# A change to a kernel

A Trainium2 kernel in raw Bass. Each change is traced through the code before it is run; then its result is given, and at the end why.

## The inputs

From the reference program:

~~~python
kernel_name = 'mk_macaron_d1_jaxref_r8_01b902'
~~~

The reference program's inputs, by name, type and shape:

~~~text
L0_attn_x: float32 [1, 1024, 256]
L0_attn_ln1_g: float32 [256]
L0_attn_ln1_b: float32 [256]
L0_attn_ln2_g: float32 [256]
L0_attn_ln2_b: float32 [256]
L0_attn_tm_g: float32 [256]
L0_attn_tm_b: float32 [256]
L0_attn_time_decay: float32 [256]
L0_attn_time_first: float32 [256]
L0_attn_Wk: float32 [256, 256]
L0_attn_Wv: float32 [256, 256]
L0_attn_Wr: float32 [256, 256]
L0_attn_Wo: float32 [256, 256]
L0_attn_bo: float32 [256]
L0_attn_cm_g: float32 [256]
L0_attn_cm_b: float32 [256]
L0_attn_Wck: float32 [256, 1024]
L0_attn_Wcv: float32 [1024, 256]
L0_attn_Wcr: float32 [256, 256]
L0_ffn_norm1_w: float32 [256]
L0_ffn_norm2_w: float32 [256]
L0_ffn_wq: float32 [256, 2048]
L0_ffn_wk: float32 [256, 512]
L0_ffn_wv: float32 [256, 512]
L0_ffn_wo: float32 [2048, 256]
L0_ffn_gate_w: float32 [256, 8]
L0_ffn_w1: float32 [8, 256, 512]
L0_ffn_w3: float32 [8, 256, 512]
L0_ffn_w2: float32 [8, 512, 256]
~~~

## The kernel

This version passes the check below. Parts that the changes do not touch are left out, as marked.

~~~python
from contextlib import ExitStack
import numpy as np
import concourse.bass as bass
from concourse import mybir
F32 = mybir.dt.float32
F32R = mybir.dt.float32r
BF16 = mybir.dt.bfloat16
F16 = mybir.dt.float16
I32 = mybir.dt.int32
U32 = mybir.dt.uint32
ALU = mybir.AluOpType
ACT = mybir.ActivationFunctionType
AX = mybir.AxisListType
P = 128
T, D = 1024, 256
NT, DC = T // P, D // P
HEADS, KVH, HD = 16, 4, 128
REP = HEADS // KVH
E, F = 8, 512
# ... lines 20 to 23 left out
IC = RI // P
HALF = 512
SCALE = float(1.0 / np.sqrt(HD))
EPS, EPS_RWKV = 1e-5, 1e-12
# ... lines 28 to 30 left out
ROUND = 12582912.0
RES = 0
# ... lines 33 to 38 stand in the diff
def scores_us(w):
    return 3 * sum(max(0.111, 0.006 + 0.00044 * (hi - lo)) for lo, hi in scores_at(w // P - 1)[1])
def group_order(more, opening=False, carry=False):
    steps = {}
    def add(engine, step, us, place, *before):
# ... lines 44 to 91 left out
        before = [(what, *blocks[n - 1][:2]) for what in ("project", "crossed", "straight", "rotated")] if n else [None] * 4
# ... lines 93 to 100 left out
    if opening:
        for t in range(4, NT):
            place = t - 2.5 if t == NT - 1 else 0.1 + 0.25 * (t - 4)
# ... lines 104 to 115 left out
    for step, before in later:
# ... lines 117 to 122 left out
        for step, (engine, us, at, before) in steps.items():
# ... lines 124 to 136 left out
        engine, us, _, _ = steps[step]
# ... lines 138 to 142 left out
EARLY = 2
# ... lines 144 to 155 left out
    found, n, last = {}, 0, [None, None]
# ... lines 157 to 162 left out
_first = [("k", 0)] + [("q0", k) for k in range(REP)]
# ... lines 164 to 166 left out
def opening():
    pe, act, dve, pool = [], [], [], []
    blocks, early = len(_first), len(_first) + REP
    for n in range(blocks):
# ... lines 171 to 186 stand in the diff
        pool += [("times_sines", *_first[n])] if n < blocks else []
        pool += [("qk_low", *_first[n - 2])] if 0 <= n - 2 < blocks and on_pool(n - 2) else []
    return {"PE": pe, "ACT": act, "DVE": dve, "Pool": pool}
FIRST = opening()
# ... lines 191 to 199 left out
def constants():
# ... lines 201 to 203 left out
    rope = np.concatenate([np.concatenate([cos, cos]), np.concatenate([-sin, sin])], axis=1)
    ident = np.eye(P, dtype=np.float32)
    r = np.arange(P)
    mask = np.where(r[None, :] <= r[:, None], 0.0, -BIG).astype(np.float32)
    before = (r[:, None] < r[None, :]).astype(np.float32) / P
# ... lines 209 to 225 left out
def macaron(nc, a, out, scratch):
    rows_dram, y_dram, xsave_dram = scratch
    with ExitStack() as ctx:
        def sb(name, shape, dt=F32, c=ctx):
            return c.enter_context(nc.sbuf_tensor(name, shape, dt))
        def sem(name):
            return ctx.enter_context(nc.semaphore(name))
        ps = ctx.enter_context(nc.psum_tensor("ps", [P, 8, 512], F32))
        h = sb("h", [P, NT, D])
        rope = sb("rope", [P, 2, T])
# ... lines 236 to 256 left out
        probs = sb("probs", [P, 2, REP, T])
# ... lines 258 to 262 left out
        ident = square[:, 0, :]
# ... lines 264 to 269 left out
        cols = sb("cols", [P, 2, 8])
        gate = sb("gate", [P, DC, E])
        place16 = sb("place16", [P, P], F16)
        stats = sb("stats", [P, NT, 6])
        meanvar = sb("meanvar", [P, NT, 2])
        mean = sb("mean", [P, NT])
        var = sb("var", [P, 2, NT])
        std = sb("std", [P, 2, NT])
        rstd = sb("rstd", [P, 2, NT])
# ... lines 279 to 281 left out
        with ExitStack() as phase:
            tokT = sb("tokT", [P, 2, DC, T], F32R, c=phase)
# ... lines 284 to 287 left out
            crossed = sb("crossed", [P, 2, HALF], c=phase)
            probsT = sb("probsT", [P, 3, 2, REP * P], F32R, c=phase)
            attnT = sb("attnT", [P, 2, 2, REP * P], F32R, c=phase)
            w_in = sb("w_in", [P, DC, REP * HD + HD], c=phase)
            with ExitStack() as routing_phase:
# ... lines 293 to 302 stand in the diff
            w1 = experts[:, :, 0:DC * F].rearrange("p e (c n) -> p e c n", c=DC)
            w3 = experts[:, :, DC * F:2 * DC * F].rearrange("p e (c n) -> p e c n", c=DC)
# ... lines 305 to 330 left out
            xT_low = sb("xT_low", [P, DC, 1 + T], F32R, c=phase)
# ... lines 332 to 335 left out
        with ExitStack() as phase:
# ... lines 337 to 347 left out
            kT_high = sb("kT_high", [P, IC, HALF], F32R, c=phase)
            kT_low = sb("kT_low", [P, IC, HALF], F32R, c=phase)
            xT_high = sb("xT_high", [P, DC, 1 + T], F32R, c=phase)
            rg = sb("rg", [P, NT // 2, 2 * D], c=phase)
            decT = sb("decT", [P, NT, D], c=phase)
            sb("values_in_place", [P, 1016], c=phase)
            Wvg = sb("Wvg", [P, DC, D], c=phase)
# ... lines 355 to 367 stand in the diff
            "tokT_high scores_ready max_ready exp_done rowinv_ready pool_step "
            "turn_done probsT_high probsT_low pv_done attnT_high attnT_low squared out_ps out_added "
            "logits_ps routing_ps pick_ready gap_ready gap_exp in_tile marked sources_ps token_ready row_ready "
            "rows_ready rows_stored base_ready x_sum hT_done hT_out rstd_ready gate_ready "
            "xs_turned xsT_high xsT_ready up_done silu_done hid_ready hid_turned hidT_ready down_done ys_ready "
# ... lines 373 to 379 stand in the diff
        added = [sem("added_even"), sem("added_odd")]
        expert_in = [sem(f"expert_in_{e}") for e in range(E)]
        pair_in = [sem(f"pair_in_{n}") for n in range(NT // 2)]
        PAR = [(NS + 1) // 2, NS // 2]
        x_dram = a["L0_attn_x"].rearrange("a (t p) d -> p (a t) d", p=P)
        out_dram = out.rearrange("a (t p) d -> p (a t) d", p=P)
        xsave = xsave_dram.rearrange("(t p) d -> p t d", p=P)
# ... lines 387 to 394 left out
        def column(name):
            return a[name].rearrange("(c p) -> p c", p=P)
        def softmax_n(gg, i, hd):
            if gg % KVH == 0 and i < EARLY:
                return gg * SOFT + (hd * EARLY + i if hd < REP else EARLY * REP)
# ... lines 400 to 406 stand in the diff
                self.users, self.last = slot_users(order)
                self.first = first = order is FIRST
                self.qk0 = 10 * KVH * f + (0 if first else len(_first) + 10 * g + (1 if g else 0))
                self.qk = {}
                for step in order["PE"]:
                    if step[0] == "project":
                        self.qk[step[1:]] = len(self.qk)
            def slot(self, step):
                return self.users[step][0]
            def v_bank(self, t):
                return V_BANK[t] if t < len(V_BANK) else 2 * self.slot(("v", t, 0))
# ... lines 418 to 424 stand in the diff
                return self.qk0 + self.qk[block]
        def out_bank(i, k, order):
            return 6 + (i + k) % 2 if i == NT - 1 and order is ORDERS[False] else 6 + i % 2
        def qk_place(what, k):
            if what in ("k", "kk"):
                return REP * HD, k, keysT[:, :, k * HALF:(k + 1) * HALF]
            half = int(what[1])
            return k * HD, half, queriesT[:, :, k, half * HALF:(half + 1) * HALF]
        block = ctx.enter_context(nc.Block())
# ... lines 434 to 446 stand in the diff
                sp.dma_start(w1[:, e], a["L0_ffn_w1"][e].rearrange("(c p) n -> p c n", p=P)).then_inc(expert_in[e], 16)
                sp.dma_start(w3[:, e], a["L0_ffn_w3"][e].rearrange("(c p) n -> p c n", p=P)).then_inc(expert_in[e], 16)
                sp.dma_start(w2[:, e], a["L0_ffn_w2"][e].rearrange("(c p) n -> p c n", p=P)).then_inc(expert_in[e], 16)
            def attention_weights(f):
                def load(g, first=False):
                    gg = f * KVH + g
                    sp.dma_start(w_in[:, :, 0:REP * HD], wq_d[:, :, bass.ds(g, 1), :]).then_inc(S["qkv_in"], 16)
# ... lines 454 to 459 stand in the diff
                        load_constants()
                    sp.dma_start(wo_in[:], wo_d[:, bass.ds(g, 1), :, :]).then_inc(S["wo_in"], 16)
                if f == 0:
                    load(0, True)
# ... lines 464 to 471 stand in the diff
                    load(g)
            def mixing_weights():
                for n, name in enumerate(("ln1_g", "ln1_b", "ln2_g", "ln2_b", "bo", "time_decay")):
# ... lines 475 to 489 left out
            def moe(f):
                sp.wait_ge(S["projected_qk"], 10 * KVH * (f + 1))
                load_expert(0)
                sp.wait_ge(S["scores_ready"], SOFT * KVH * (f + 1))
                for e in (1, 5, 6, 7):
                    load_expert(e)
                sp.wait_ge(S["pv_done"], NT * KVH * (f + 1))
# ... lines 497 to 500 left out
                sp.dma_start(x, x_dram if f == 0 else xsave).then_inc(S["x_back"], 16)
# ... lines 502 to 506 left out
                for n in range(NT // 2):
                    pair = slice(2 * n, 2 * n + 2)
                    sp.dma_start(x[:, pair, :], y_choices[0, :, pair, :]).then_inc(pair_in[n], 16)
                    sp.dma_start(second[:, pair, :], y_choices[1, :, pair, :]).then_inc(pair_in[n], 16)
            attention_weights(0)
# ... lines 512 to 517 stand in the diff
                sp.dma_start(out_dram[:, 2 * n:2 * n + 2, :], x[:, 2 * n:2 * n + 2, :]).then_inc(S["stored"], 16)
            sp.wait_ge(S["stored"], 16 * (NT // 2))
        @block.gpsimd
        def _(pool):
            def split(g_n, dst, src, arrived, need, signal):
                pool.wait_ge(S[arrived], need * (g_n + 1))
                one = ones[:, 0:1].rearrange("p (a b) -> p a b", a=1).broadcast_to([P, src.shape[1], src.shape[2]])
                pool.tensor_tensor(dst[:, 0], src, one, ALU.mult).then_inc(S[signal], 1)
                pool.wait_ge(S[signal], 2 * g_n + 1)
                pool.tensor_tensor(dst[:, 1], src, dst[:, 0].bitcast(F32), ALU.subtract).then_inc(S[signal], 1)
            def group(f, g, order):
                grp = Group(f, g, order)
                for what, i, k in order["Pool"]:
                    if what == "wo_split":
                        continue
                    if what == "w_split":
                        pool.wait_ge(S["projected_qk"], grp.qk_n(("q1", REP - 1)) + 1)
                        split(grp.gg + 1, w_qkv, w_in[:], "qkv_in", 32, "w_split")
                        continue
                    _, half, dst = qk_place(i, k)
                    n, (direct, across) = grp.qk_n((i, k)), grp.terms((i, k))
                    if what == "qk_low":
                        pool.wait_ge(S["qk_high"], len(_first) * f + grp.qk[i, k] + 1)
                        if grp.qk[i, k] or f:
                            pool.wait_ge(S["qk_ready"], n)
                        pool.tensor_tensor(dst[:, 1], direct, dst[:, 0].bitcast(F32), ALU.subtract
                                           ).then_inc(S["qk_ready"], 1)
                        continue
                    pool.wait_ge(S["cross_ready"], n + 1)
                    if what == "times_sines":
                        pool.tensor_tensor(across, across, rope[:, 1, half * HALF:(half + 1) * HALF], ALU.mult
                                           ).then_inc(S["sines_in"], 1)
                        continue
                    r = n - len(_first) * (f + 1)
                    pool.tensor_tensor(across, across, rope[:, 1, half * HALF:(half + 1) * HALF], ALU.mult
                                       ).then_inc(S["rotated"], 1)
                    pool.wait_ge(S["rotated"], 3 * r + 1)
                    pool.wait_ge(S["straight_ready"], n + 1)
                    pool.tensor_tensor(dst[:, 0], direct, across, ALU.add).then_inc(S["rotated"], 1)
                    pool.wait_ge(S["rotated"], 3 * r + 2)
                    pool.tensor_tensor(direct, direct, across, ALU.add).then_inc(S["rotated"], 1)
                    pool.wait_ge(S["rotated"], 3 * r + 3)
                    pool.tensor_tensor(dst[:, 1], direct, dst[:, 0].bitcast(F32), ALU.subtract).then_inc(S["qk_ready"], 1)
                if order is SECOND or order is ORDERS[True]:
                    if g:
                        pool.wait_ge(S["out_ps"], 2 * NT * grp.gg)
                    else:
                        pool.wait_ge(S["v_done_ps"], NT * (f + 1))
                    split(grp.gg + 1, w_o[(grp.gg + 1) % 2], wo_in[:], "wo_in", 16, "wo_split")
            def first_weights(f):
                pool.wait_ge(S["w_split"], 2 * KVH * f + 1)
                pool.tensor_tensor(w_qkv[:, 1], w_in[:], w_qkv[:, 0].bitcast(F32), ALU.subtract).then_inc(S["w_split"], 1)
            def value_weights(f):
                pool.wait_ge(S["wv_high"], f + 1)
                pool.tensor_tensor(w_v[:, 1], wv_in[:], w_v[:, 0].bitcast(F32), ALU.subtract).then_inc(S["wv_low"], 1)
# ... lines 573 to 586 stand in the diff
                group(f, KVH - 1, ORDERS[False])
# ... lines 588 to 600 left out
            def moe(f):
# ... lines 602 to 610 left out
                        scatter(f, tau - 1)
# ... lines 612 to 620 stand in the diff
            attention(1)
            moe(1)
        @block.scalar
        def _(act):
            n_std = [0]
            def sqrt(k=1):
                n_std[0] += 1
                act.wait_ge(S["var_ready"], n_std[0])
                act.activation(std[:, 0:k, :], var[:, 0:k, :], ACT.Sqrt).then_inc(S["std_ready"], 1)
            def group(f, g, order):
                grp = Group(f, g, order)
                gg = grp.gg
                for what, i, k in order["ACT"]:
                    if what == "crossed":
                        n, (_, across), s = grp.qk_n((i, k)), grp.terms((i, k)), grp.slot(("project", i, k))
                        scale = SCALE if i in ("k", "kk") else 1.0
# ... lines 637 to 642 stand in the diff
                        act.activation(across[64:128, :], ps[0:64, 2 * s, :], ACT.Copy, scale=scale
                                       ).then_inc(S["cross_ready"], 1)
                    if what == "qk_high":
# ... lines 646 to 651 stand in the diff
                    if what == "exp":
# ... lines 653 to 658 stand in the diff
                                       bias=negmax[:, m:m + 1], scale=-1.0, accum_out=rowsum[:, r:r + 1]).then_inc(S["exp_done"], 1)
                    if what == "high":
                        m = turns_before(i) + k
                        act.wait_ge(S["turn_done"], TURNS * gg + m + 1)
                        act.activation(probsT[:, m % 3, 0, :], ps[:, 4 + m % 2, :], ACT.Copy).then_inc(S["probsT_high"], 1)
                    if what == "attn_high":
                        act.wait_ge(S["pv_done"], NT * gg + i + 1)
                        act.activation(attnT[:, i % 2, 0, :], ps[:, 6 + i % 2, :], ACT.Copy).then_inc(S["attnT_high"], 1)
                    if what == "hT_out":
                        act.wait_ge(S["hT_done"], NT * f + i + 1)
                        act.activation(hT[:, i].rearrange("p c n -> p (c n)"), ps[:, i % 3, 0:D], ACT.Copy
                                       ).then_inc(S["hT_out"], 1)
            def first_weights(f):
                act.wait_ge(S["qkv_in"], 32 * (KVH * f + 1))
                act.activation(w_qkv[:, 0], w_in[:], ACT.Copy).then_inc(S["w_split"], 1)
# ... lines 674 to 693 stand in the diff
                    group(f, g, ORDERS[True])
                group(f, KVH - 1, ORDERS[False])
            def split_up(f, tau, k, e):
# ... lines 697 to 699 left out
                block = slice(k * DC * F, (k + 1) * DC * F)
                act.activation(parts13[:, par, 0, block], experts[:, bass.ds(e, 1), block], ACT.Copy
# ... lines 702 to 707 stand in the diff
                                   scale=cols[:, c, N2:N2 + 1]).then_inc(S["xsT_high"], 1)
# ... lines 709 to 712 left out
            def take_hid(f, tau):
                act.wait_ge(S["hid_turned"], NS * f + tau + 1)
                act.activation(hidT[:, tau % 2, :], ps[:, 6, :], ACT.Copy).then_inc(S["hidT_ready"], 1)
            def take_ys(f, tau):
# ... lines 717 to 720 left out
                act.activation(ys[:, par, :], ps[:, 7, 0:D], ACT.Copy).then_inc(S["ys_ready"], 1)
# ... lines 722 to 725 left out
            def moe(f):
                sqrt()
                act.wait_ge(S["rstd_ready"], f + 1)
                for t in range(NT):
                    act.activation(rows_out[:, t, :], h[:, t, :], ACT.Copy, scale=rstd[:, 0, t:t + 1]).then_inc(S["rows_ready"], 1)
# ... lines 731 to 784 left out
            def deviations(level, half, k=1):
                n_std[0] += 1
                cols4 = slice(4 * half, 4 * half + 4)
# ... lines 788 to 804 left out
            def take(half):
                act.wait_ge(S["z_turned"], 1 + half)
                for c in range(DC):
                    act.activation(xT[:, c, 1 + half * HALF:1 + (half + 1) * HALF], ps[:, 4 + 2 * half + c, :], ACT.Identity,
                                   scale=cols[:, c, TMG:TMG + 1], bias=cols[:, c, TMB:TMB + 1]).then_inc(S["xT_taken"], 1)
            def mix_shifted(half):
                place = slice(half * HALF, (half + 1) * HALF)
# ... lines 812 to 817 left out
            def high(half):
                for c in range(DC):
                    place = slice(1 + half * HALF, 1 + (half + 1) * HALF)
# ... lines 821 to 836 left out
            def receptance(n):
# ... lines 838 to 840 left out
                if n >= 4:
                    act.wait_ge(S["cv_used"], n - 3)
                act.activation(rg[:, n % 4, 0:D], ps[:, n % 4, 0:D], ACT.Sigmoid).then_inc(S["cr_sig"], 1)
            def rwkv():
                act.wait_ge(S["small_in"], 16 * 4)
                act.activation(cr_high[:], Wcr[:], ACT.Copy).then_inc(S["wk_high"], 1)
                act.wait_ge(S["xT_edge"], 1)
                act.activation(xT_high[:, :, 0:1], xT[:, :, 0:1], ACT.Copy).then_inc(S["xT_high"], 1)
# ... lines 849 to 883 left out
                first_weights(1)
# ... lines 885 to 898 stand in the diff
        def _(dve):
            steps = [0]
            def link(ins):
                steps[0] += 1
# ... lines 903 to 957 stand in the diff
                dve.wait_ge(S["out_added"], REP * NT * KVH * (f + 1))
            def group(f, g, order):
                grp = Group(f, g, order)
                gg = grp.gg
                for what, i, k in order["DVE"]:
                    if what == "straight":
# ... lines 964 to 966 left out
                        if order is FIRST and grp.qk[i, k] >= 4:
                            dve.wait_ge(S["qk_ready"], n - 3)
                        dve.scalar_tensor_tensor(out=direct, in0=ps[:, 2 * s, :],
                                                 scalar=SCALE if i in ("k", "kk") else 1.0,
                                                 in1=rope[:, 0, half * HALF:(half + 1) * HALF],
                                                 op0=ALU.mult, op1=ALU.mult).then_inc(S["straight_ready"], 1)
                    if what == "qk_sum":
                        n, (direct, across) = grp.qk_n((i, k)), grp.terms((i, k))
                        dve.wait_ge(S["sines_in"], len(_first) * f + grp.qk[i, k] + 1)
                        dve.wait_ge(S["straight_ready"], n + 1)
                        dve.tensor_tensor(direct, direct, across, ALU.add).then_inc(S["qk_sum"], 1)
                    if what == "qk_low":
                        n, (direct, _), (_, _, dst) = grp.qk_n((i, k)), grp.terms((i, k)), qk_place(i, k)
                        dve.wait_ge(S["qk_high"], len(_first) * f + grp.qk[i, k] + 1)
# ... lines 981 to 986 stand in the diff
                                          ).then_inc(S["v_low"], 1)
                    if what == "max":
                        s, w, m = 2 * grp.slot(("scores", i, k)), (i % NT + 1) * P, (i % 2) * REP + k
# ... lines 990 to 995 left out
                    if what == "low":
                        m = turns_before(i) + k
                        dve.wait_ge(S["probsT_high"], TURNS * gg + m + 1)
                        dve.tensor_tensor(probsT[:, m % 3, 1, :], ps[:, 4 + m % 2, :], probsT[:, m % 3, 0, :].bitcast(F32),
                                          ALU.subtract).then_inc(S["probsT_low"], 1)
                    if what == "attn_low":
                        m = (i % 4) * REP
                        dve.wait_ge(S["attnT_high"], NT * gg + i + 1)
                        dve.tensor_tensor(attnT[:, i % 2, 1, :], ps[:, 6 + i % 2, :], attnT[:, i % 2, 0, :].bitcast(F32),
                                          ALU.subtract).then_inc(S["attnT_low"], 1)
                        dve.reciprocal(rowinv[:, m:m + REP], rowsum[:, m:m + REP]).then_inc(S["rowinv_ready"], 1)
                    if what == "added":
# ... lines 1008 to 1010 left out
                        for hd in (2 * k, 2 * k + 1):
                            if hd:
                                dve.wait_ge(S["out_added"], REP * (NT * gg + i) + hd)
                            dve.scalar_tensor_tensor(out=h[:, i % NT, :], in0=ps[:, out_bank(i, k, order), (hd % 2) * D:(hd % 2 + 1) * D],
                                                     scalar=rowinv[:, m + hd:m + hd + 1], in1=h[:, i % NT, :],
                                                     op0=ALU.mult, op1=ALU.add).then_inc(S["out_added"], 1)
# ... lines 1017 to 1114 left out
                dve.tensor_scalar(var[:, 0, :], var[:, 1, :], EPS, None, ALU.add).then_inc(S["var_ready"], 1)
# ... lines 1116 to 1159 left out
            def spread(level, half):
                n_std[0] += 1
                cols4 = slice(4 * half, 4 * half + 4)
# ... lines 1163 to 1168 left out
            def invert(level, half, n, k=1):
                cols4 = slice(4 * half, 4 * half + 4)
                dve.wait_ge(S["std_ready"], n)
                link(dve.reciprocal(inverse_of[:, level, 0:k, cols4], deviation[:, level, 0:k, cols4]))
            def shift(level, half):
                cols4 = slice(4 * half, 4 * half + 4)
# ... lines 1175 to 1190 left out
            def mix(half):
                place, next_place = slice(half * HALF, (half + 1) * HALF), slice(1 + half * HALF, 1 + (half + 1) * HALF)
# ... lines 1193 to 1217 left out
            def low(half):
                place = slice(1 + half * HALF, 1 + (half + 1) * HALF)
# ... lines 1220 to 1232 left out
                        dve.tensor_tensor(relu[:, n % 4, :], relu[:, n % 4, :], relu[:, n % 4, :], ALU.mult).then_inc(S["ck_sq"], 1)
# ... lines 1234 to 1238 left out
            def gated_value(n):
                dve.wait_ge(S["cr_sig"], n + 1)
                dve.wait_ge(S["cv_done"], n + 1)
                link(dve.tensor_tensor(rg[:, n % 4, 0:D], rg[:, n % 4, 0:D], ps[:, 4 + n % 4, 0:D], ALU.mult))
                dve.tensor_tensor(x[:, n, :], x[:, n, :], rg[:, n % 4, 0:D], ALU.add).then_inc(S["cv_used"], 1)
                dve.wait_ge(S["cv_used"], n + 1)
                return dve.bn_stats(stats[:, n, :], x[:, n, :])
            def rwkv():
# ... lines 1247 to 1315 left out
                dve.wait_ge(S["dve_step"], step)
# ... lines 1317 to 1329 left out
                dve.wait_ge(S["dve_step"], step)
# ... lines 1331 to 1335 left out
                gated_value(0)
                gated_value(1)
                low(1)
# ... lines 1339 to 1350 stand in the diff
            attention(1)
# ... lines 1352 to 1371 stand in the diff
                    group(f, g, ORDERS[True])
                group(f, KVH - 1, ORDERS[False])
# ... lines 1374 to 1380 left out
            def group(f, g, order):
                grp = Group(f, g, order)
                gg = grp.gg
                every = slice(None)
                for step in order["PE"]:
                    what, i, k = step
                    if step in grp.users:
# ... lines 1388 to 1391 left out
                        if user is not None and user[0] == "scores":
                            pe.wait_ge(S["exp_done"], softmax_n(of.gg, user[1], user[2]) + 1)
                        elif user is not None and user[0] == "v":
# ... lines 1395 to 1404 stand in the diff
                            last = products(ps[:, grp.v_bank(i), :], parts(tokT, c, slice(i * P, (i + 1) * P)), parts(w_v, c),
                                            c == 0, c == DC - 1)
                        last.then_inc(S["v_done_ps"], 1)
                    if what == "project":
                        pe.wait_ge(S["w_split"], 2 * (gg + (1 if i in ("q1", "kk") or order is FIRST else 2)))
# ... lines 1410 to 1414 left out
                    if what == "scores":
                        if order is FIRST and i == 0:
                            pe.wait_ge(S["qk_ready"], 10 * gg + k + 2)
                        elif i % NT == 0 and k == 0 and order is not FIRST:
                            pe.wait_ge(S["qk_ready"], 10 * (gg + i // NT) + 5)
                        if i == 4:
                            pe.wait_ge(S["qk_ready"], 10 * gg + 6 + k + 1)
# ... lines 1422 to 1511 left out
            def down(f, tau):
# ... lines 1513 to 1518 left out
                for c in range(FC):
                    place = slice(2 * DC * F + c * D, 2 * DC * F + (c + 1) * D)
# ... lines 1521 to 1580 left out
            def squares_in(th):
                for ic in range(IC):
# ... lines 1583 to 1587 left out
                    for c in range(DC):
                        if ic == 0:
                            pe.wait_ge(S["xT_low"], 1 + DC * th + c + 1)
                        place, key_of = slice(th * HALF, (th + 1) * HALF), slice(ic * P, (ic + 1) * P)
# ... lines 1592 to 1594 left out
                for t in range(4):
                    n = th * 4 + t
                    pe.wait_ge(S["ck_relu"], th * IC + 4 + t + 1)
                    place = slice(1 + n * P, 1 + (n + 1) * P)
# ... lines 1599 to 1602 left out
            def value(n):
                pe.wait_ge(S["kT_ready"], IC * (n // 4 + 1))
                if n >= 4:
                    pe.wait_ge(S["cv_used"], n - 3)
                place = slice(n % 4 * P, (n % 4 + 1) * P)
                for ic in range(IC):
                    last = products(ps[:, 4 + n % 4, 0:D], [kT_high[:, ic, place], kT_low[:, ic, place]],
                                    [cv_high[:, ic], cv_low[:, ic]], ic == 0, ic == IC - 1)
                last.then_inc(S["cv_done"], 1)
            def rwkv():
# ... lines 1613 to 1641 left out
                value(0)
                value(1)
                value(2)
                pe.wait_ge(S["cr_sig"], 4)
# ... lines 1646 to 1653 stand in the diff
            attention(1)
            moe(1)
_INS = ["L0_attn_x", "L0_attn_ln1_g", "L0_attn_ln1_b", "L0_attn_ln2_g", "L0_attn_ln2_b", "L0_attn_tm_g",
        "L0_attn_tm_b", "L0_attn_time_decay", "L0_attn_time_first", "L0_attn_Wv", "L0_attn_Wr", "L0_attn_Wo",
# ... lines 1658 to 1667 left out
    for name, value in given.items():
# ... lines 1669 to 1678 left out
~~~

## The check

Each version is built for the chip and then run in the instruction-level simulator with its race detector on. The run must end, and the outputs must be finite and agree with the reference within bounds. A version can fail by a data race, a semaphore race, a deadlock, NaN or inf, wrong values, a read of memory that it has not written, or a refusal by the build. The simulator fills memory that was never written with NaN and refuses most reads of bytes that still belong to an earlier tile.

## Change 1, to the kernel above

~~~diff
--- before.py
+++ after.py
@@ -33,6 +33,7 @@
 TURNS = NT * (NT + 1) // 2
 SOFT = NT * REP
 SPINS = (9, 18, 15, 54, 40, 12)
+OPENING_SPINS = 20
 def turns_before(i):
     return i * (i + 1) // 2
 HOP = 0.24
@@ -171,16 +172,22 @@
         pe += [("project", *_first[n])]
         if n >= 2:
             pe += [("v", n - 2, 0)]
+    pe += [("late_turn", t, 0) for t in range(NT // 2, NT)]
     for k in range(REP):
         pe += [("scores", i, k) for i in range(EARLY)]
         pe += [("v", 3 + k, 0)] if k < REP - 1 else []
     for n in range(early):
         act += [("crossed", *_first[n])] if n < blocks else []
+        act += [("late_sqrt", 0, 0)] if n == 0 else []
         act += [("qk_high", *_first[n - 2])] if 0 <= n - 2 < blocks else []
+        act += [("late_y", t, 0) for t in (2 * n, 2 * n + 1)] if n in (2, 3) else []
+        act += [("late_high", c, 0) for c in range(DC)] if n == 4 else []
         act += [("exp", i, n - 4) for i in range(EARLY) if 0 <= n - 4 < REP]
         act += [("v_high", n - 5, 0)] if 0 <= n - 5 < 4 else []
         dve += [("straight", *_first[n])] if n < blocks else []
         dve += [("qk_sum", *_first[n - 1])] if 0 <= n - 1 < blocks else []
+        dve += [("late_h", 0, 0)] if n == 1 else []
+        dve += [("late_low", c, 0) for c in range(DC)] if n == 5 else []
         dve += [("qk_low", *_first[n - 2])] if 0 <= n - 2 < blocks and not on_pool(n - 2) else []
         dve += [("max", i, n - 4) for i in range(EARLY) if 0 <= n - 4 < REP]
         dve += [("v_low", n - 5, 0)] if 0 <= n - 5 < 4 else []
@@ -293,10 +300,11 @@
                 hT = sb("hT", [P, NT, DC, P], c=routing_phase)
             w_qkv = sb("w_qkv", [P, 2, DC, REP * HD + HD], F32R, c=phase)
             wo_in = sb("wo_in", [P, REP, D], c=phase)
-            w_o = [sb("w_o_even", [P, 2, REP, D], F32R, c=phase), None]
+            w_o = [None, None]
             with ExitStack() as opening_phase:
                 w_v = sb("w_v", [P, 2, DC, KVH * HD], F32R, c=opening_phase)
             w_o[1] = sb("w_o_odd", [P, 2, REP, D], F32R, c=phase)
+            w_o[0] = sb("w_o_even", [P, 2, REP, D], F32R, c=phase)
         wv_in = straight
         with ExitStack() as phase:
             experts = sb("experts", [P, E, 3 * DC * F], c=phase)
@@ -355,13 +363,14 @@
             bdW = sb("bdW", [P, DC, D], c=phase)
         relu = mixT[:].rearrange("p c (k n) -> p (c k) n", k=2)
         second = mixT[:].rearrange("p c (t d) -> p (c t) d", d=D)
-        crossed4 = probs[:, 0, :, EARLY * P:EARLY * P + HALF]
+        crossed4 = [crossed[:, 0, :], crossed[:, 1, :], probs[:, 0, 2, EARLY * P:EARLY * P + HALF],
+                    probs[:, 0, 0, EARLY * P:EARLY * P + HALF]]
         straight4 = probs[:, 1, :, EARLY * P:EARLY * P + HALF]
         N1, N2, TMG, TMB, CMG, CMB, TF, TD = range(8)
         OUTER, FIRST_NORM, INNER, LAST_NORM = range(4)
         S = {}
         for name in (
-            "square_in consts_in x_in x_in_last cols_in qkv_in wo_in saved x_back stored "
+            "square_in consts_in x_in x_in_last cols_in n1_in rope_in saved_late qkv_in wo_in saved x_back stored "
             "h_ready owner_ready dve_step consts_ready var_ready std_ready y_ready turned xT_ready "
             "w_split wo_split projected_qk v_done_ps wv_in wv_high wv_low cross_ready straight_ready rotated qk_ready v_high v_low "
             "sines_in qk_sum qk_high "
@@ -373,7 +382,7 @@
             "w13_high w13_low wts_ready weighted "
             "rows_in ck_in cv_in small_in wk_high wk_low xT_edge dec_done decsum_ps shift_ready h_normed z_ready z_turned "
             "xT_taken mix_half mix_ready m_done z_sum vs_ps vmix_ready u_done r_done r_ready r_used "
-            "xT_done xT_high xT_low ck_done ck_relu ck_sq kT_high kT_ready cr_done cr_sig cv_done cv_used x_final"
+            "xT_done xT_high xT_low ck_done ck_relu ck_sq kT_high kT_ready cr_done cr_sig cv_done cv_used"
         ).split():
             S[name] = sem(name)
         xs_in = [sem("xs_in_even"), sem("xs_in_odd")]
@@ -400,7 +409,6 @@
             return gg * SOFT + i * REP + hd
         ORDERS = {more: group_order(more, carry=True)[0] for more in (True, False)}
         SECOND = group_order(True, opening=True)[0]
-        TURN_OF = [0, 1]
         class Group:
             def __init__(self, f, g, order):
                 self.gg = f * KVH + g
@@ -418,7 +426,7 @@
             def terms(self, block):
                 n = self.qk[block]
                 if self.first:
-                    return straight4[:, n % 4, :], crossed4[:, n % 4, :]
+                    return straight4[:, n % 4, :], crossed4[n % 4]
                 r = self.qk0 - len(_first) * (self.gg // KVH + 1) + n
                 return straight[:, r % 2, :], crossed[:, r % 2, :]
             def qk_n(self, block):
@@ -434,13 +442,11 @@
         @block.sync
         def _(sp):
             sp.dma_start(x[:, 0:4, :], x_dram[:, 0:4, :]).then_inc(S["x_in"], 16)
-            sp.dma_start(x[:, 4:NT, :], x_dram[:, 4:NT, :]).then_inc(S["x_in_last"], 16)
             def load_constants():
-                for n, name in enumerate(("L0_ffn_norm1_w", "L0_ffn_norm2_w", "L0_attn_tm_g", "L0_attn_tm_b",
+                for n, name in enumerate(("L0_ffn_norm2_w", "L0_attn_tm_g", "L0_attn_tm_b",
                                           "L0_attn_cm_g", "L0_attn_cm_b", "L0_attn_time_first", "L0_attn_time_decay")):
                     with nc.allow_non_contiguous_dma(reason="256 single features"):
-                        sp.dma_start(cols[:, :, n], column(name)).then_inc(S["cols_in"], 16)
-                sp.dma_start(rope[:], a["c_rope"].rearrange("p (k t) -> p k t", k=2)).then_inc(S["consts_in"], 16)
+                        sp.dma_start(cols[:, :, 1 + n], column(name)).then_inc(S["cols_in"], 16)
                 sp.dma_start(small[:], a["c_small"]).then_inc(S["consts_in"], 16)
                 sp.dma_start(gate[:], chunks("L0_ffn_gate_w")).then_inc(S["consts_in"], 16)
             def load_expert(e):
@@ -454,6 +460,10 @@
                     sp.dma_start(w_in[:, :, REP * HD:], wk_d[:, :, bass.ds(g, 1), :]).then_inc(S["qkv_in"], 16)
                     if first:
                         sp.dma_start(square[:], a["c_square"].rearrange("p (k n) -> p k n", k=3)).then_inc(S["square_in"], 16)
+                        with nc.allow_non_contiguous_dma(reason="256 single features"):
+                            sp.dma_start(cols[:, :, N1], column("L0_ffn_norm1_w")).then_inc(S["n1_in"], 16)
+                        sp.dma_start(x[:, 4:NT, :], x_dram[:, 4:NT, :]).then_inc(S["x_in_last"], 16)
+                        sp.dma_start(rope[:], a["c_rope"].rearrange("p (k t) -> p k t", k=2)).then_inc(S["rope_in"], 16)
                     if g == 0:
                         sp.dma_start(wv_in[:], wv_d).then_inc(S["wv_in"], 16)
                     if first:
@@ -464,8 +474,10 @@
                 else:
                     sp.wait_ge(S["m_done"], 1)
                     load(0)
-                    sp.wait_ge(S["x_final"], 1)
-                    sp.dma_start(xsave, x).then_inc(S["saved"], 16)
+                    sp.wait_ge(S["cv_used"], NT // 2)
+                    sp.dma_start(xsave[:, 0:4, :], x[:, 0:4, :]).then_inc(S["saved"], 16)
+                    sp.wait_ge(S["cv_used"], NT)
+                    sp.dma_start(xsave[:, 4:NT, :], x[:, 4:NT, :]).then_inc(S["saved_late"], 16)
                 for g in range(1, KVH):
                     sp.wait_ge(S["w_split"], 2 * (f * KVH + g))
                     sp.wait_ge(S["wo_split"], 2 * (f * KVH + g))
@@ -512,6 +524,7 @@
             moe(0)
             attention_weights(1)
             sp.wait_ge(S["saved"], 16)
+            sp.wait_ge(S["saved_late"], 16)
             moe(1)
             for n in range(NT // 2):
                 sp.wait_ge(S["x_sum"], NT + 2 * n + 2)
@@ -573,14 +586,12 @@
             def attention(f):
                 if f == 0:
                     first_weights(f)
-                value_weights(f)
-                if f == 0:
-                    pool.wait_ge(S["consts_in"], 16 * 3)
+                    value_weights(f)
+                    pool.wait_ge(S["rope_in"], 16)
                 group(f, 0, FIRST)
-                if f == 0:
-                    pool.wait_ge(S["qk_ready"], len(_first))
-                    pool.wait_ge(S["consts_ready"], 1)
-                    split(f * KVH, w_o[0], wo_in[:], "wo_in", 16, "wo_split")
+                pool.wait_ge(S["qk_ready"], 10 * KVH * f + len(_first))
+                pool.wait_ge(S["consts_ready"], 1)
+                split(f * KVH, w_o[0], wo_in[:], "wo_in", 16, "wo_split")
                 group(f, 0, SECOND)
                 for g in range(1, KVH - 1):
                     group(f, g, ORDERS[True])
@@ -612,9 +623,9 @@
                 scatter(f, NS - 1)
             def rwkv():
                 pool.wait_ge(S["kT_ready"], 2 * IC)
+                pool.wait_ge(S["h_ready"], NT + NT // 2)
                 first_weights(1)
-                pool.wait_ge(S["wo_split"], 2 * KVH + 1)
-                pool.tensor_tensor(w_o[0][:, 1], wo_in[:], w_o[0][:, 0].bitcast(F32), ALU.subtract).then_inc(S["wo_split"], 1)
+                value_weights(1)
             attention(0)
             moe(0)
             rwkv()
@@ -637,6 +648,10 @@
                         act.wait_ge(S["projected_qk"], n + 1)
                         if order is FIRST and grp.qk[i, k] >= 4:
                             act.wait_ge(S["qk_sum"], len(_first) * f + grp.qk[i, k] - 3)
+                        elif order is FIRST and grp.qk[i, k] == 3 and f:
+                            act.wait_ge(S["saved"], 16)
+                        elif order is SECOND and grp.qk[i, k] == 0:
+                            act.wait_ge(S["qk_ready"], n)
                         elif order is not FIRST:
                             act.wait_ge(S["qk_ready"], n - 1)
                         act.activation(across[0:64, :], ps[64:128, 2 * s, :], ACT.Copy, scale=scale)
@@ -646,6 +661,12 @@
                         (direct, _), (_, _, dst) = grp.terms((i, k)), qk_place(i, k)
                         act.wait_ge(S["qk_sum"], len(_first) * f + grp.qk[i, k] + 1)
                         act.activation(dst[:, 0], direct, ACT.Copy).then_inc(S["qk_high"], 1)
+                    if what == "late_sqrt":
+                        stream_sqrt(1)
+                    if what == "late_y":
+                        take_y(f, i)
+                    if what == "late_high":
+                        token_high(f, 1, i)
                     if what == "v_high":
                         act.wait_ge(S["v_done_ps"], NT * f + i + 1)
                         act.activation(values[:, 0, i, :], ps[:, grp.v_bank(i), :], ACT.Copy).then_inc(S["v_high"], 1)
@@ -653,6 +674,8 @@
                         n, w, slot_n = softmax_n(gg, i, k), (i % NT + 1) * P, grp.slot(("scores", i, k))
                         m, r = (i % 2) * REP + k, (i % 4) * REP + k
                         at, _ = scores_at(i % NT)
+                        if order is FIRST and f:
+                            act.wait_ge(S["saved_late"], 16)
                         act.wait_ge(S["max_ready"], n + 1)
                         act.activation(probs[:, i % 2, k, 0:w],
                                        ps[:, 2 * slot_n:2 * slot_n + 2, :].rearrange("p b n -> p (b n)")[:, at:at + w], ACT.Exp,
@@ -674,20 +697,26 @@
             def value_weights(f):
                 act.wait_ge(S["wv_in"], 16 * (f + 1))
                 act.activation(w_v[:, 0], wv_in[:], ACT.Copy).then_inc(S["wv_high"], 1)
+            def stream_sqrt(half):
+                n_std[0] += 1
+                cols4 = slice(4 * half, 4 * half + 4)
+                act.wait_ge(S["var_ready"], n_std[0])
+                act.activation(std[:, :, cols4], var[:, :, cols4], ACT.Sqrt).then_inc(S["std_ready"], 1)
+            def take_y(f, t):
+                act.wait_ge(S["h_ready"], NT * f + t + 1)
+                act.activation(y[:, t, :], h[:, t, :], ACT.Copy, scale=rstd[:, 1, t:t + 1]).then_inc(S["y_ready"], 1)
+            def token_high(f, half, c):
+                act.wait_ge(S["n1_in"], 16)
+                act.wait_ge(S["turned"], NT * f + 4 * half + 4)
+                act.activation(tokT[:, 0, c, half * HALF:(half + 1) * HALF], ps[:, 2 * c + half, :], ACT.Copy,
+                               scale=cols[:, c, N1:N1 + 1]).then_inc(S["tokT_high"], 1)
+            def stream_start(f):
+                for t in range(NT // 2):
+                    take_y(f, t)
+                for c in range(DC):
+                    token_high(f, 0, c)
+                value_weights(f)
             def attention(f):
-                for t in range(NT):
-                    act.wait_ge(S["h_ready"], NT * f + t + 1)
-                    act.activation(y[:, t, :], h[:, t, :], ACT.Copy, scale=rstd[:, 1, t:t + 1]).then_inc(S["y_ready"], 1)
-                if f == 0:
-                    act.wait_ge(S["cols_in"], 16 * 8)
-                for half in range(2):
-                    act.wait_ge(S["turned"], NT * TURN_OF[f] + 4 * half + 4)
-                    for c in range(DC):
-                        act.activation(tokT[:, 0, c, half * HALF:(half + 1) * HALF], ps[:, 4 + 2 * half + c, :], ACT.Copy,
-                                       scale=cols[:, c, N1:N1 + 1]).then_inc(S["tokT_high"], 1)
-                value_weights(f)
-                if f:
-                    act.wait_ge(S["saved"], 16)
                 group(f, 0, FIRST)
                 group(f, 0, SECOND)
                 for g in range(1, KVH - 1):
@@ -702,6 +731,8 @@
                                ).then_inc(S["w13_high"], 1)
             def take_xs(f, tau):
                 par = tau % 2
+                if tau == 0:
+                    act.wait_ge(S["cols_in"], 16 * 7)
                 act.wait_ge(S["xs_turned"], NS * f + tau + 1)
                 for c in range(DC):
                     act.activation(xsT[:, par, 0, c, :], ps[:, 4 + par, c * P:(c + 1) * P], ACT.Copy,
@@ -885,14 +916,14 @@
                 squares(1)
                 for n in range(4, NT):
                     receptance(n)
-                act.wait_ge(S["wo_in"], 16 * (KVH + 1))
-                act.activation(w_o[0][:, 0], wo_in[:], ACT.Copy).then_inc(S["wo_split"], 1)
+                stream_sqrt(0)
+                stream_start(1)
+            stream_sqrt(0)
             first_weights(0)
-            sqrt(2)
+            stream_start(0)
             attention(0)
             moe(0)
             rwkv()
-            sqrt(2)
             attention(1)
             moe(1)
         @block.vector
@@ -903,55 +934,61 @@
                 ins.then_inc(S["dve_step"], 1)
                 dve.wait_ge(S["dve_step"], steps[0])
             n_std = [0]
-            n_turn = [0]
-            def rstds(k=1):
+            late = [0]
+            def stream_norms(half):
                 n_std[0] += 1
-                dve.wait_ge(S["std_ready"], n_std[0])
-                link(dve.reciprocal(rstd[:, 0:k, :], std[:, 0:k, :]))
-            def aggregate():
-                for t in range(NT):
+                cols4 = slice(4 * half, 4 * half + 4)
+                for t in range(4 * half, 4 * half + 4):
                     last = dve.bn_aggr(meanvar[:, t, :], stats[:, t, :])
                 link(last)
-            def two_norms(eps1, eps2):
-                link(dve.tensor_scalar(var[:, 0, :], meanvar[:, :, 1], eps1, None, ALU.add))
-                link(dve.reciprocal(std[:, 0, :], var[:, 0, :]))
-                link(dve.tensor_tensor(var[:, 1, :], meanvar[:, :, 1], std[:, 0, :], ALU.mult))
-                dve.tensor_scalar(var[:, 1, :], var[:, 1, :], eps2, None, ALU.add).then_inc(S["var_ready"], 1)
-                rstds(2)
+                link(dve.tensor_scalar(var[:, 0, cols4], meanvar[:, cols4, 1], EPS, None, ALU.add))
+                link(dve.reciprocal(std[:, 0, cols4], var[:, 0, cols4]))
+                link(dve.tensor_tensor(var[:, 1, cols4], meanvar[:, cols4, 1], std[:, 0, cols4], ALU.mult))
+                dve.tensor_scalar(var[:, 1, cols4], var[:, 1, cols4], EPS, None, ALU.add).then_inc(S["var_ready"], 1)
+                return n_std[0]
+            def stream(half, n):
+                cols4 = slice(4 * half, 4 * half + 4)
+                dve.wait_ge(S["std_ready"], n)
+                link(dve.reciprocal(rstd[:, :, cols4], std[:, :, cols4]))
+                for t in range(4 * half, 4 * half + 4):
+                    dve.tensor_scalar(h[:, t, :], x[:, t, :], meanvar[:, t, 0:1], rstd[:, 0, t:t + 1],
+                                      ALU.subtract, ALU.mult).then_inc(S["h_ready"], 1)
+            def token_low(f, half, c):
+                place = slice(half * HALF, (half + 1) * HALF)
+                dve.wait_ge(S["n1_in"], 16)
+                dve.wait_ge(S["tokT_high"], 4 * f + 2 * half + c + 1)
+                dve.scalar_tensor_tensor(
+                    out=tokT[:, 1, c, place], in0=ps[:, 2 * c + half, :], scalar=cols[:, c, N1:N1 + 1],
+                    in1=tokT[:, 0, c, place].bitcast(F32), op0=ALU.mult, op1=ALU.subtract).then_inc(S["xT_ready"], 2)
             dve.memset(ones[:], 1.0)
             dve.memset(causal[:, 0:T - P], 0.0)
             link(dve.memset(ones16[:], 1.0 / P))
             def attention(f):
                 if f == 0:
-                    for t in range(NT):
-                        dve.wait_ge(S["x_in" if t < 4 else "x_in_last"], 16)
+                    dve.wait_ge(S["x_in"], 16)
+                    for t in range(NT // 2):
                         last = dve.bn_stats(stats[:, t, :], x[:, t, :])
                     link(last)
-                aggregate()
-                two_norms(EPS, EPS)
-                for t in range(NT):
-                    dve.tensor_scalar(h[:, t, :], x[:, t, :], meanvar[:, t, 0:1], rstd[:, 0, t:t + 1],
-                                      ALU.subtract, ALU.mult).then_inc(S["h_ready"], 1)
-                if f == 0:
+                    stream(0, stream_norms(0))
                     dve.wait_ge(S["square_in"], 16)
                     dve.tensor_copy(square16[:], square[:]).then_inc(S["consts_ready"], 1)
                     link(dve.tensor_copy(causal[:, T - P:T], square[:, 1, :]))
-                    dve.wait_ge(S["cols_in"], 16 * 8)
-                n_turn[0] += 1
-                for half in range(2):
-                    place = slice(half * HALF, (half + 1) * HALF)
+                    dve.wait_ge(S["x_in_last"], 16)
+                    for t in range(NT // 2, NT):
+                        last = dve.bn_stats(stats[:, t, :], x[:, t, :])
+                    link(last)
+                    late[0] = stream_norms(1)
                     for c in range(DC):
-                        dve.wait_ge(S["tokT_high"], 4 * f + 2 * half + c + 1)
-                        dve.scalar_tensor_tensor(
-                            out=tokT[:, 1, c, place], in0=ps[:, 4 + 2 * half + c, :], scalar=cols[:, c, N1:N1 + 1],
-                            in1=tokT[:, 0, c, place].bitcast(F32), op0=ALU.mult, op1=ALU.subtract).then_inc(S["xT_ready"], 2)
+                        token_low(f, 0, c)
+                    dve.wait_ge(S["rope_in"], 16)
+                group(f, 0, FIRST)
+                group(f, 0, SECOND)
                 if f == 0:
-                    dve.wait_ge(S["consts_in"], 16 * 3)
+                    dve.wait_ge(S["consts_in"], 16 * 2)
+                    dve.wait_ge(S["cols_in"], 16 * 7)
                     for c in range(DC):
                         dve.tensor_scalar(gate[:, c, :], gate[:, c, :], cols[:, c, N2:N2 + 1], None, ALU.mult
                                           ).then_inc(S["gate_ready"], 1)
-                group(f, 0, FIRST)
-                group(f, 0, SECOND)
                 for g in range(1, KVH - 1):
                     group(f, g, ORDERS[True])
                 group(f, KVH - 1, ORDERS[False])
@@ -981,6 +1018,10 @@
                         dve.wait_ge(S["qk_ready"], n)
                         dve.tensor_tensor(dst[:, 1], direct, dst[:, 0].bitcast(F32), ALU.subtract
                                           ).then_inc(S["qk_ready"], 1)
+                    if what == "late_h":
+                        stream(1, late[0])
+                    if what == "late_low":
+                        token_low(f, 1, i)
                     if what == "v_low":
                         dve.wait_ge(S["v_high"], NT * f + i + 1)
                         dve.tensor_tensor(values[:, 1, i, :], ps[:, grp.v_bank(i), :], values[:, 0, i, :].bitcast(F32), ALU.subtract
@@ -1339,12 +1380,16 @@
                 gated_value(2)
                 add_h(2)
                 add_h(3)
-                gated_value(3)
+                link(gated_value(3))
                 squares(1)
-                for n in range(4, NT):
-                    last = gated_value(n)
-                link(last)
-                dve.sem_inc(S["x_final"], 1)
+                stream(0, stream_norms(0))
+                gated_value(4)
+                gated_value(5)
+                for c in range(DC):
+                    token_low(1, 0, c)
+                gated_value(6)
+                link(gated_value(7))
+                late[0] = stream_norms(1)
             attention(0)
             moe(0)
             rwkv()
@@ -1352,20 +1397,22 @@
             moe(1)
         @block.tensor
         def _(pe):
-            n_turn = [0]
-            pe.wait_ge(S["square_in"], 16)
             def spin(n, bank=4):
                 for _ in range(n):
                     pe.matmul(ps[:, bank, :], ones16[:], ones16x4, start=True, stop=True)
+            def turn_tokens(f, t):
+                pe.wait_ge(S["y_ready"], NT * f + t + 1)
+                for c in range(DC):
+                    last = pe.transpose(ps[:, 2 * c + t // 4, (t % 4) * P:(t % 4 + 1) * P], y[:, t, c * P:(c + 1) * P], ident)
+                last.then_inc(S["turned"], 1)
             def attention(f):
-                for t in range(NT):
-                    pe.wait_ge(S["y_ready"], NT * n_turn[0] + t + 1)
-                    for c in range(DC):
-                        last = pe.transpose(ps[:, 4 + 2 * (t // 4) + c, (t % 4) * P:(t % 4 + 1) * P], y[:, t, c * P:(c + 1) * P],
-                                            ident)
-                    last.then_inc(S["turned"], 1)
-                pe.wait_ge(S["xT_ready"], NT * n_turn[0] + 4)
-                n_turn[0] += 1
+                if f == 0:
+                    pe.wait_ge(S["dve_step"], 1)
+                    spin(OPENING_SPINS)
+                    pe.wait_ge(S["square_in"], 16)
+                    for t in range(NT // 2):
+                        turn_tokens(f, t)
+                pe.wait_ge(S["xT_ready"], NT * f + 4)
                 group(f, 0, FIRST)
                 group(f, 0, SECOND)
                 for g in range(1, KVH - 1):
@@ -1395,10 +1442,15 @@
                             pe.wait_ge(S["v_low"], NT * f + user[1] + 1)
                         elif user is not None:
                             pe.wait_ge(S["straight_ready"], of.qk_n(user[1:]) + 1)
+                    if what == "late_turn":
+                        turn_tokens(f, i)
                     if what == "v":
                         if i == 0:
                             pe.wait_ge(S["wv_low"], f + 1)
-                            pe.wait_ge(S["xT_ready"], NT * n_turn[0])
+                            if f:
+                                pe.wait_ge(S["cv_used"], NT)
+                        if i == 4:
+                            pe.wait_ge(S["xT_ready"], NT * (f + 1))
                         if i == 6:
                             pe.wait_ge(S["v_low"], NT * f + 3)
                         for c in range(DC):
@@ -1646,8 +1698,13 @@
                 last_half(1)
                 value(3)
                 squares_in(1)
-                for n in range(4, NT):
-                    value(n)
+                value(4)
+                value(5)
+                pe.wait_ge(S["cr_sig"], NT)
+                for t in range(NT // 2):
+                    turn_tokens(1, t)
+                value(6)
+                value(7)
             attention(0)
             moe(0)
             rwkv()
~~~

### Trace

1. Hunks in order.
- Constants: `OPENING_SPINS = 20`.
- `opening()`: PE gains `late_turn` 4..7. ACT gains `late_sqrt`, `late_y`, `late_high`. DVE gains `late_h`, `late_low`.
- SBUF: `w_o_even` moves behind `w_o_odd`. `crossed4` becomes four slices, two in `crossed` and two in `probs[:, 0]`.
- Semaphores `n1_in`, `rope_in`, `saved_late` are added; `x_final` and `TURN_OF` go.
- SP: column, rope and x loads are reordered, and `xsave` is stored in two halves.
- Pool: `w_o[0]` is split after FIRST for both f, and `value_weights(1)` moves into `rwkv`.
- ACT and DVE: the norm, token and turn stream runs by halves, the first half for f = 1 inside `rwkv`. The gate scaling moves after SECOND.
- PE: turns move to banks `2*c + t//4`, and `v` gets new waits.

2. SBUF space. `w_v` is 2·2·512·4 = 8192 bytes and `w_o_odd` is 2·4·256·4 = 8192 bytes. Since `w_v` is freed first, `w_o_odd` takes its exact place and `w_o_even` (8192) follows. The total equals the old one. `w_v` now lies where `w_o_even` lay. `w_o_odd` over `w_v` is guarded by `pool.wait_ge(S["v_done_ps"], NT * (f + 1))`, and `w_o_even` no longer touches `w_v`.

3. Does `w_v` in `rwkv` land on live bytes? The old code wrote `w_o[0]` at those same 8192 bytes, on ACT after `receptance(7)` and on Pool. The new `value_weights(1)` runs on ACT after `receptance(7)`, `stream_sqrt(0)` and the token copies. Pool additionally waits `h_ready` 12 and `wv_high` 2. Both are no earlier than before in their streams.

4. Sqrt counters. ACT for f = 0: `stream_sqrt(0)` takes n = 1, `late_sqrt` n = 2. DVE: `stream_norms(0)` is 1, `stream_norms(1)` is 2, stored in `late[0]`. In `rwkv` both sides add one for half 0 after the squares; for half 1 DVE adds one at the end of `rwkv` and ACT one at `late_sqrt`. DVE waits in `stream(1, late[0])` at n = 1 of FIRST; ACT runs `late_sqrt` after `crossed` 0, which needs only the first projection. The orders match.

5. Token counts. `h_ready`, `y_ready` and `turned` each rise by 8 per f; `tokT_high` rises by 4, and `xT_ready` by 2 · 4 = 8. PE waits `NT*f + 4`: 4 and 12, each met by two `token_low` of half 0. `v` 4 waits 8 or 16, met by all four. `v` 3 reads tokens 384..511, inside the first half. SECOND comes after `v` 4 on PE, so its half-1 projections also see complete tokens.

6. Could FIRST deadlock? PE after five projects and `v` 0..2 waits `y_ready` 5..8. ACT issues `late_y` 4,5 at n = 2 and 6,7 at n = 3, which need `h_ready` from DVE at n = 1. ACT `late_high` at n = 4 waits `turned` 8; PE reaches this without needing scores. DVE at n = 4 does `max` (0,0), (1,0), which need scores after the turns and `qk_ready` 2, already due by n = 3. At n = 5 `late_low` needs ACT's `late_high`, placed before `exp`. Then `v` 4 follows the scores of k = 1, and its `xT_ready` increments come before `max` k = 1 on DVE. No cycle appears.

7. PSUM. Half 0 turns use banks 0 and 2; half 1 turns use 1 and 3. Projections use `ps[:, 2 * s, :]`, even banks only. In `rwkv`, receptance uses banks 0..3, and `pe.wait_ge(S["cr_sig"], NT)` closes that before the turns. Values use banks 4..7; `pe.wait_ge(S["cv_used"], NT)` before `v` 0 closes reuse of those. Does `late_turn` overwrite `v` 0..2, not yet drained by ACT? `V_BANK` is left out; the new `cv_used` wait fits banks within 4..7. Do early scores touch banks 1 or 3 before `late_low` reads them at n = 5? Scores (0,0) and (1,0) are 128 and 256 columns starting at `scores_at(i)`, also left out. An even-bank placement is safe, and no printed line shows otherwise.

8. `probs` aliases. x evidently lies in `probs[:, 0]`, given the waits: slice 3 of `crossed4` is `probs[:, 0, 0, 256:768]`, and ACT waits `saved` before that block at f = 1. `exp` waits `saved_late`. At f = 0, ACT has seen `h_ready` 4, so x tiles 0..3 are read. Tiles 4..7 are read by `late_h`, and any `exp` follows a `max`, later on DVE. Slice 2 sits in `probs[:, 0, 2]`; if y lies there, its first half is already turned, because ACT waits on a later projection. The declarations of x and y are left out.

9. `crossed4[0]` and `[1]` now share `crossed` with SECOND. Block 4 reuses slice 0 after `qk_sum` ≥ 5f + 1. SECOND block 0 waits `qk_ready` n = 5 (45 at f = 1), so all of FIRST has finished; block 1 waits n − 1 = 5 too. This closes the alias.

10. `rwkv` ordering. ACT receptance 4..7 needs `cv_used` 1..4, provided by `gated_value(3)` before DVE waits for sqrt. DVE `stream(0)` needs ACT sqrt; PE does `value(4)`, `value(5)` before the turns, so `gated_value(4)` and `(5)` get `cv_done` 5 and 6. `token_low` needs the turns, which need `y_ready` 12 and `cr_sig` 8. `value(6)`, `value(7)` then serve the last two. Pool waits `h_ready` 12, which DVE gives. SP waits `cv_used` 4 and 8. Nothing circles. `link(gated_value(3))` and `link(gated_value(7))` complete the stats before each `bn_aggr`, matching the Trainium skill's VectorE page: a same-engine read-after-write needs a semaphore.

11. `tokT` half 0 is written in `rwkv` while `value(6)` may still read `kT_high`, `kT_low`, `cv_high`. `kT_high` stands behind left-out allocations (337 to 347), so the overlap with the first 16 KiB of the phase cannot be formed.

12. DMA counts. `cols_in` has seven loads into columns 1..7, waited at 112 by DVE and by `take_xs`. `n1_in` covers column 0, waited by both engines. `consts_in` has two loads, waited at 32. `rope_in` is waited by Pool and DVE before use. `saved` and `saved_late` get 16 each. SP's g = 1 load at f = 1 waits `wo_split` 10, given by Pool's split after FIRST, whose `wo_in` 80 is already loaded.

13. PE spin: `dve_step` ≥ 1 is the linked `ones16` memset. Bank 4 is unused then. `ident` is guarded by `square_in` before the first transpose. `square16` precedes `token_low` on DVE, so `xT_ready` 4 covers PE's use.

14. Removed helpers `aggregate`, `two_norms`, `rstds`: the visible callers are gone. Lines 1116 to 1159 are left out and could call `rstds`, though `rstd_ready` needs an increment that `rstds` does not give.

15. Weighing: every visible count and order closes. The riskiest new access is the late turn into banks 1 and 3 beside live `v` and score banks, with `tokT` written in `rwkv` next. The waits on `cr_sig`, `cv_used`, `saved` and `qk_ready` close the visible parts. The forecast is a pass, with some risk of a race in the unseen layout.

Verdict before the run: it passes the check (chance of passing: 72 in 100).

### Result

The version passed the check. It also gave the right result on a Trainium2 chip.

## Why change 1 passed

A near version failed with a data race:

~~~text
RaceCondition: Single-core race (core 0)
READ(rope) without proper synchronization with prior op WRITE(rope) that updates consts_in to 16, but this READ only waited on consts_in >= 0. The prior op is SDMA packets on HWDGE queue of SP (qSPDynamicHW) engines 0,1,2,3,4,5,6,7,8,9,10,11,12,13,14,15 (#14 on engine 0).
Prior Instruction I-66 :  SP DMACopy out=[dt.float32@rope_set:[[2048, 128], [1, 2048]]] in=[dt.float32@in_c_rope_dram_set:[[2048, 128], [1, 2048]]] queue=qSPDynamicHW mode=Copy oob_is_err=True cce_op=AluOpType.bypass single_packet=False ant_dge_precooked=True  update:S[consts_in]+=16
[cut]
~~~

From that version to this one:

~~~diff
--- before.py
+++ after.py
@@ -371,5 +371,5 @@
         S = {}
         for name in (
-            "square_in consts_in x_in x_in_last cols_in n1_in saved_late qkv_in wo_in saved x_back stored "
+            "square_in consts_in x_in x_in_last cols_in n1_in rope_in saved_late qkv_in wo_in saved x_back stored "
             "h_ready owner_ready dve_step consts_ready var_ready std_ready y_ready turned xT_ready "
             "w_split wo_split projected_qk v_done_ps wv_in wv_high wv_low cross_ready straight_ready rotated qk_ready v_high v_low "
@@ -448,5 +448,4 @@
                     with nc.allow_non_contiguous_dma(reason="256 single features"):
                         sp.dma_start(cols[:, :, 1 + n], column(name)).then_inc(S["cols_in"], 16)
-                sp.dma_start(rope[:], a["c_rope"].rearrange("p (k t) -> p k t", k=2)).then_inc(S["consts_in"], 16)
                 sp.dma_start(small[:], a["c_small"]).then_inc(S["consts_in"], 16)
                 sp.dma_start(gate[:], chunks("L0_ffn_gate_w")).then_inc(S["consts_in"], 16)
@@ -465,4 +464,5 @@
                             sp.dma_start(cols[:, :, N1], column("L0_ffn_norm1_w")).then_inc(S["n1_in"], 16)
                         sp.dma_start(x[:, 4:NT, :], x_dram[:, 4:NT, :]).then_inc(S["x_in_last"], 16)
+                        sp.dma_start(rope[:], a["c_rope"].rearrange("p (k t) -> p k t", k=2)).then_inc(S["rope_in"], 16)
                     if g == 0:
                         sp.dma_start(wv_in[:], wv_d).then_inc(S["wv_in"], 16)
@@ -588,5 +588,5 @@
                     first_weights(f)
                     value_weights(f)
-                    pool.wait_ge(S["consts_in"], 16 * 3)
+                    pool.wait_ge(S["rope_in"], 16)
                 group(f, 0, FIRST)
                 pool.wait_ge(S["qk_ready"], 10 * KVH * f + len(_first))
@@ -981,8 +981,9 @@
                     for c in range(DC):
                         token_low(f, 0, c)
+                    dve.wait_ge(S["rope_in"], 16)
                 group(f, 0, FIRST)
                 group(f, 0, SECOND)
                 if f == 0:
-                    dve.wait_ge(S["consts_in"], 16 * 3)
+                    dve.wait_ge(S["consts_in"], 16 * 2)
                     dve.wait_ge(S["cols_in"], 16 * 7)
                     for c in range(DC):
~~~

The easiest place to break is the first read of `rope`. DVE's "straight" step multiplies by `rope[:, 0, ...]`, and Pool's "times_sines" by `rope[:, 1, ...]`. Before the change, DVE ran `dve.wait_ge(S["consts_in"], 16 * 3)` ahead of the gate scaling, and so ahead of FIRST. That wait also covered `rope`.

Change 1 moves the gate scaling, and its `consts_in` wait, behind SECOND. What keeps `rope` safe is the new `dve.wait_ge(S["rope_in"], 16)` just before `group(f, 0, FIRST)`, with `pool.wait_ge(S["rope_in"], 16)` for Pool. The load now has its own semaphore. DVE's f = 0 wait also serves f = 1, since `rope` is loaded once.

The near version kept the load on `consts_in` and had DVE wait for 48 only after SECOND. The message names WRITE(rope) by I-66 and a READ that "only waited on consts_in >= 0". It does not name the reader. Pool had waited for 48, so it is likely DVE's first "straight". The rule comes from the DMA page of the Trainium skill, which says that the data has landed only once the full increment has arrived, and from the message, which asks that the read be synchronised with that write.

The trace in hindsight. Step 12 decides it, in one clause: "`rope_in` is waited by Pool and DVE before use". That is true, but the step does not say that the old `consts_in` wait of 48 had covered DVE and moved behind SECOND.

One false step. Step 2: "`w_o_even` no longer touches `w_v`". It did not touch it before either, since `w_o_even` was allocated ahead of `w_v` in separate bytes.

Steps 7 (`V_BANK`, `scores_at`), 8 (places of x and y), 11 (`kT_high`) and 14 (possible callers of `rstds`) rested on left-out lines or a guess. The pass shows that the checker found no race or build fault there; it does not show the layout itself.

To carry over. When a block that carries a DMA wait is moved later on an engine, list every buffer loaded under that semaphore and find, before each buffer's first read on that same engine, a wait on the load or on a signal that another engine gives after its own wait on the load. Another engine's wait alone, with no such signal waited for, does not cover it.
